# A change to a kernel

A Trainium2 kernel in raw Bass. Each change is traced through the code before it is run; then its result is given, and at the end why.

## The inputs

The reference program's inputs, by name, type and shape:

~~~text
x: float32 [1, 1024, 128]
ctx_1024: float32 [1, 6404, 128]
itok_BxS_0_255: int32 [1, 1024]
L0_attn_key_in: float32 [8, 256, 128]
L0_attn_value: float32 [8, 256, 128]
L0_attn_qkv_w: float32 [384, 128]
L0_attn_qkv_b: float32 [384]
L0_attn_off_w: float32 [32, 128]
L0_attn_lin2_w: float32 [1, 32]
L0_attn_lin2_b: float32 [1]
L0_xattn_Wqkv: float32 [4, 384, 128]
L0_xattn_bqkv: float32 [4, 384]
L0_xattn_Wo: float32 [4, 128, 128]
L0_xattn_bo: float32 [4, 128]
L0_xattn_Wq_c: float32 [4, 128, 128]
L0_xattn_Wkv_c: float32 [4, 256, 128]
L0_xattn_Wo_c: float32 [4, 128, 128]
L0_xattn_Wg: float32 [4, 512, 128]
L0_xattn_Wu: float32 [4, 512, 128]
L0_xattn_Wd: float32 [4, 128, 512]
L0_xattn_n1: float32 [4, 128]
L0_xattn_n2: float32 [4, 128]
L0_xattn_n3: float32 [4, 128]
L0_xattn_nf: float32 [128]
L0_ffn_Wr: float32 [128, 8]
L0_ffn_br: float32 [8]
L0_ffn_W1: float32 [8, 128, 512]
L0_ffn_b1: float32 [8, 512]
L0_ffn_W2: float32 [8, 512, 128]
L0_ffn_b2: float32 [8, 128]
~~~

## The kernel

This version passes the check below. Parts that the changes do not touch are left out, as marked.

~~~python
from contextlib import ExitStack
import numpy as np
import concourse.bass as bass
from concourse import mybir
ALU = mybir.AluOpType
ACT = mybir.ActivationFunctionType
F32 = mybir.dt.float32
BF16 = mybir.dt.bfloat16
I32 = mybir.dt.int32
AX_X = mybir.AxisListType.X
P = 128
T = 1024
D = 128
NT = T // P
CH = 512
NCH = T // CH
TPC = CH // P
WINDOWS = (4, 16, 64, 32)
WH = len(WINDOWS)
WD = D // WH
LAYERS = 4
LN_EXP = "natural_log_exp_and_others"
H = 16
HD = D // H
QUADS = H // 4
# ... lines 26 to 31 left out
FT = F // P
# ... lines 33 to 35 left out
E = 8
# ... lines 37 to 39 left out
MT = MF // P
# ... lines 41 to 46 left out
C_ID, C_MEAN, C_MASKT, C_MASKQ, C_NEGI, C_HM, C_REL = 0, 128, 256, 384, 512, 640, 644
# ... lines 48 to 52 left out
WA_QK, WA_V, WA_BV, WA_SM = 0, 4 * D, 5 * D, 6 * D
# ... lines 54 to 59 left out
WW_Q, WW_K, WW_V, WW_BV, WW_OFF, WW_SM = 0, D, 2 * D, 3 * D, 4 * D, 4 * D + WD
WW_COLS = 4 * D + WD + 4
# ... lines 62 to 64 left out
def attention_steps():
    maxima = []
    for u, (g, c) in enumerate(UNITS):
        mine = []
        for t in range(TPC * c, TPC * (c + 1)):
# ... lines 70 to 72 left out
            width = P * (t % TPC + 1)
# ... lines 74 to 84 left out
    for u, (g, c) in enumerate(UNITS):
        blocks = TPC * (c + 1)
# ... lines 87 to 98 left out
    while maxima or products or outs:
# ... lines 100 to 106 left out
        if products:
# ... lines 108 to 111 left out
            else:
                diag = 0.7 if q[3] >= TPC * UNITS[q[2]][1] else 0.0
# ... lines 114 to 149 left out
def build(nc, x_t, seg_row, seg_col, consts, tables, win_w, mem_t, layer_a, layer_b, router, w1, w2,
# ... lines 151 to 154 left out
    with ctx:
        ps = ctx.enter_context(nc.psum_tensor("ps", [P, 8, CH], F32))
# ... lines 157 to 160 left out
        mask_q = sb("mask_q", [P, P], BF16)
        neg_i = sb("neg_i", [P, P], BF16)
        ident, mean_w = con[:, C_ID:C_ID + P], con[:, C_MEAN:C_MEAN + P]
        head_mask = con[:, C_HM:C_HM + WH]
        rel = con[:, C_REL:C_REL + T]
# ... lines 166 to 187 left out
        max_q = sb("max_q", [P, 2, 4, TPC])
        max_f = sb("max_f", [P, 2, 4, TPC])
        max_s = sb("max_s", [4 * TPC, P])
        max_p = sb("max_p", [4 * TPC, 2, 3, P], BF16)
# ... lines 192 to 197 left out
        def sem(name):
            if name not in names:
                names[name] = pool[len(names)]
            return names[name]
# ... lines 202 to 213 left out
        def chain(eng, name):
            s, n = sem(name), [0]
            def link(ins):
                n[0] += 1
                ins.then_inc(s, 1)
                eng.wait_ge(s, n[0])
            return link
        def chunk(c):
            return slice(c * CH, (c + 1) * CH)
        def tile(t):
            return slice(t * P, (t + 1) * P)
        def norm(tag, src, dst, layer, eps, weight=None, made=None, order=range(NCH)):
            centred, squared, mean_ps, var_ps = (
                sem(tag + x) for x in ("_centred", "_squared", "_mean_ps", "_var_ps"))
            logged, root, ready = (sem(tag + x) for x in ("_logged", "_root", "_ready"))
            x = cen if layer else src
            def on_pe(pe):
                if layer:
                    for i, c in enumerate(order):
# ... lines 233 to 236 left out
                for i, c in enumerate(order):
# ... lines 238 to 240 left out
            def on_act(act):
                for i, c in enumerate(order):
# ... lines 243 to 247 left out
                for i, c in enumerate(order):
                    act.wait_ge(var_ps, i + 1)
                    nc.scalar.activation(rs[:, chunk(c)], ps[:, 6 + c, :], ACT.Ln,
                                         bias=eps).then_inc(logged, 1)
                    act.wait_ge(logged, i + 1)
                    nc.scalar.activation(rs[:, chunk(c)], rs[:, chunk(c)], ACT.Exp,
                                         scale=-0.5).then_inc(root, 1)
            def on_dve(dve):
                if layer:
                    for i, c in enumerate(order):
# ... lines 258 to 261 left out
                for i, c in enumerate(order):
                    dve.wait_ge(root, i + 1)
                    if weight is None:
                        nc.vector.tensor_tensor(dst[:, chunk(c)], x[:, chunk(c)], rs[:, chunk(c)],
                                                ALU.mult).then_inc(ready, 1)
                    else:
                        nc.vector.scalar_tensor_tensor(dst[:, chunk(c)], x[:, chunk(c)], weight,
                                                       rs[:, chunk(c)], ALU.mult, ALU.mult).then_inc(ready, 1)
            return (on_pe, on_act, on_dve, ready) if dst is not None else (on_pe, on_act, root)
        def load_phase(win):
            with phase() as block:
                got, cast = sem("got"), sem("cast")
                @block.sync
                def _(sp):
                    sp.dma_start(x_res[:, :], x_t).then_inc(got, 16)
                    sp.dma_start(con[:, :], consts).then_inc(got, 16)
                    sp.dma_start(win[:, :], win_w).then_inc(loaded, 16)
# ... lines 279 to 295 left out
                def _(dve):
# ... lines 297 to 299 left out
                    nc.vector.tensor_copy(mask_q[:, :], con[:, C_MASKQ:C_MASKQ + P])
                    nc.vector.tensor_copy(neg_i[:, :], con[:, C_NEGI:C_NEGI + P])
            end_phase()
        def segments(v, link):
            v.wait_ge(loaded, 16 * 10)
            link(nc.vector.tensor_copy(seg_q[:, :], seg_i))
            for t in range(NT):
                nc.vector.tensor_scalar(mask_near[:, t, :], tab[:, R_IOTA:R_IOTA + NEAR],
                                        seg_q[:, t:t + 1], NEG, ALU.is_gt, ALU.mult)
# ... lines 309 to 311 left out
            link(nc.vector.tensor_scalar(flag[:, 2:3], flag[:, 0:1], float(NEAR - 1), None, ALU.is_gt))
# ... lines 313 to 315 left out
        def window_phase(win):
            q_m = [big[:, 2 * T * i:2 * T * (i + 1)].bitcast(F32) for i in range(WH)]
            k_t = big[:, 8 * T:10 * T].bitcast(F32)
            v_n = big[:, 10 * T:12 * T].bitcast(F32).rearrange("p (t d) -> p t d", t=NT)
            relu = big[:, 12 * T:14 * T].bitcast(F32)
            prob_q = [big[:, 14 * T + 2 * T * i:16 * T + 2 * T * i].bitcast(F32) for i in range(3)]
            hide = [big[:, (20 + i) * T:(21 + i) * T] for i in range(3)]
            off = big[0:WD, 24 * T:26 * T].bitcast(F32)
            more = parts[:, :, :, :].rearrange("p a b t -> p (a b t)").bitcast(F32).rearrange("p (g n) -> p g n", n=CH)
            more2 = o_n[:, :, :].rearrange("p a b -> p (a b)").rearrange("p (g n) -> p g n", n=CH)
            prob_t = ([prob[:, i // 2, i % 2, :] for i in range(8)] + [more[:, i, :] for i in range(6)]
                      + [more2[:, i, :] for i in range(2)])
            slots = len(prob_t)
            dx = sb("dx", [P, 1 + WH, NT])
            bq_m = sb("bq_m", [P, WH])
            wmax = sb("wmax", [P, 2, WH * NT])
            wbias = sb("wbias", [P, WH * NT])
            wsum = sb("wsum", [P, WH * NT])
            wrec = sb("wrec", [P, WH * NT])
            scale = 2.0 / float(np.sqrt(T))
            units = [(t, i) for t in range(NT) for i in range(WH)]
            with phase() as block:
# ... lines 338 to 344 stand in the diff
                    w = NT - t
                    for b in range(0, w, 4):
                        groups.append((len(groups), n, b, min(4, w - b)))
                by_unit = {n: [g for g in groups if g[1] == n] for n in range(len(units))}
                @block.tensor
                def _(pe):
# ... lines 351 to 379 stand in the diff
                            bank = ps[:, 2 * (n % 2) + b // CH, 0:nn]
                            nc.tensor.matmul(bank, q_m[i][:, tile(t)], k_t[:, t * P + b:t * P + b + nn],
                                             start=True, stop=False)
                            mm = nc.tensor.matmul(bank, neg_i[:, :], hide[n % 3][:, b:b + nn],
                                                  start=False, stop=True)
                        mm.then_inc(s_ps, 1)
                    def turn(n):
                        pe.wait_ge(p_n, n + 1)
                        for g, _, b, cnt in by_unit[n]:
                            if g >= 2:
                                pe.wait_ge(pt_ok, g - 1)
                            for k in range(cnt):
                                mm = nc.tensor.transpose(ps[:, 4 + g % 2, tile(k)],
                                                         prob_q[n % 3][:, tile(b + k)], ident)
                            mm.then_inc(pt_ps, 1)
                    def values(t):
                        if t >= 2:
                            pe.wait_ge(o_ok, t - 1)
                        mine = [by_unit[WH * t + i] for i in range(WH)]
                        pe.wait_ge(pt_ok, mine[-1][-1][0] + 1)
                        for b in range(NT - t):
                            for i in range(WH):
                                g = mine[i][b // 4][0]
                                mm = nc.tensor.matmul(ps[i * WD:(i + 1) * WD, 6 + t % 2, 0:P],
                                                      v_n[:, t + b, i * WD:(i + 1) * WD],
                                                      prob_t[g % slots][:, tile(b % 4)],
# ... lines 406 to 412 stand in the diff
                    for n in range(len(units) + 1):
                        if n + 2 < len(units):
                            scores(n + 2)
                        if n < len(units):
                            turn(n)
                        if n >= WH and n % WH == 0:
                            values(n // WH - 1)
# ... lines 420 to 444 stand in the diff
                    act.wait_ge(z_ps, 1)
# ... lines 446 to 451 stand in the diff
                        act.wait_ge(m_ok, n + 1)
                        if n >= 3:
                            act.wait_ge(pt_ps, by_unit[n - 3][-1][0] + 1)
                        if w > CH:
                            src = ps[:, 2 * (n % 2):2 * (n % 2) + 2, :].rearrange("p a b -> p (a b)")[:, 0:w]
                        else:
                            src = ps[:, 2 * (n % 2), 0:w]
                        nc.scalar.activation(prob_q[n % 3][:, 0:w], src, ACT.Exp, bias=wbias[:, n:n + 1],
                                             scale=scale, accum_out=wsum[:, n:n + 1]).then_inc(p_ok, 1)
                    def take(n):
                        for g, _, b, cnt in by_unit[n]:
                            act.wait_ge(pt_ps, g + 1)
                            if g >= slots:
                                act.wait_ge(o_ps, groups[g - slots][1] // WH + 1)
                            nc.scalar.copy(prob_t[g % slots][:, 0:cnt * P], ps[:, 4 + g % 2, 0:cnt * P]
                                           ).then_inc(pt_ok, 1)
                    for n in range(len(units) + 1):
                        if n < len(units):
                            exps(n)
                        if n >= 1:
                            take(n - 1)
                @block.vector
                def _(dve):
                    link = chain(dve, "dve_step")
                    norm_dve(dve)
# ... lines 477 to 496 stand in the diff
                        dve.wait_ge(s_ps, n + 1)
                        if w > CH:
                            src = ps[:, 2 * (n % 2):2 * (n % 2) + 2, :].rearrange("p a b -> p (a b)")[:, 0:w]
                        else:
                            src = ps[:, 2 * (n % 2), 0:w]
                        link(nc.vector.tensor_reduce(wmax[:, 0, n:n + 1], src, AX_X, ALU.max))
                        nc.vector.tensor_scalar(wbias[:, n:n + 1], wmax[:, 0, n:n + 1], -scale, None,
                                                ALU.mult).then_inc(m_ok, 1)
                    def normalise(n):
                        t, i = units[n]
                        w = T - t * P
                        dve.wait_ge(p_ok, n + 1)
                        link(nc.vector.reciprocal(wrec[:, n:n + 1], wsum[:, n:n + 1]))
                        nc.vector.tensor_scalar(prob_q[n % 3][:, 0:w], prob_q[n % 3][:, 0:w], wrec[:, n:n + 1],
                                                None, ALU.mult).then_inc(p_n, 1)
                    def add_out(t):
                        dve.wait_ge(o_ps, t + 1)
                        nc.vector.tensor_tensor(x_res[:, tile(t)], x_res[:, tile(t)], ps[:, 6 + t % 2, 0:P],
                                                ALU.add).then_inc(o_ok, 1)
# ... lines 516 to 521 stand in the diff
                            add_out((n - 6) // WH)
                    add_out(NT - 1)
            end_phase()
        def self_attention_phase(layer):
            steps = attention_steps()
            scale = HD ** -0.5
            heads = [slice(4 * g, 4 * g + 4) for g in range(QUADS)]
            closed = [s[1] for s in steps if s[0] == "value" and s[4]]
            out_n = {s[2]: s[1] for s in steps if s[0] == "outT"}
            diagonal = [s[1] for s in steps if s[0] == "value" and s[3] >= TPC * UNITS[s[2]][1]]
            with phase() as block:
                wb_ok, proj, roped, took = sem("wb_ok"), sem("proj"), sem("roped"), sem("took")
                part1, part2, part3 = sem("part1"), sem("part2"), sem("part3")
                rest = sem("rest")
                spread = [sem(f"spread{c}") for c in range(NCH)]
                v_ps, v_ok = sem("v_ps"), sem("v_ok")
                ring_in, ring_out = sem("ring_in"), sem("ring_out")
                max_ok = sem("max_ok")
                max_split = sem("max_split")
                max_rows = [sem(f"max_rows{u % 2}") for u in range(len(UNITS))]
                score_in, prob_ok, value_ok = sem("score_in"), sem("prob_ok"), sem("value_ok")
                ot_ok = sem("ot_ok")
                causal_ok = sem("causal_ok")
                turned, taken, made = sem("turned"), sem("taken"), sem("made")
# ... lines 546 to 549 left out
                def _(sp):
                    sp.dma_start(wb[:, :], layer_b[bass.ds(layer, 1), :, :].rearrange("a p n -> (a p) n")
                                 ).then_inc(wb_ok, 16)
                    for c in range(NCH):
                        for want, ready in enumerate((part1, part2, part3)):
# ... lines 555 to 560 left out
                    for u, (g, c) in enumerate(UNITS):
# ... lines 562 to 567 left out
                def _(pe):
                    norm_pe(pe)
                    for c in range(NCH):
                        pe.wait_ge(h_ok, c + 1)
                        for i in range(4):
                            nc.tensor.matmul(ps[:, 4 * c + i, :], wa[:, WA_QK + i * D:WA_QK + (i + 1) * D],
                                             h[:, chunk(c)], start=True, stop=True).then_inc(proj, 1)
                    for c in range(NCH):
                        pe.wait_ge(took, 4)
                        for t in range(TPC):
                            mm = nc.tensor.matmul(ps[:, c, tile(t)], h[:, tile(TPC * c + t)],
# ... lines 579 to 582 left out
                    def turn_output(c):
                        pe.wait_ge(prob_ok, 2 * closed[-1] + 2)
                        pe.wait_ge(ring_out, max(n for u, n in out_n.items() if UNITS[u][1] == c) + 1)
                        for t in range(TPC):
                            mm = nc.tensor.transpose(ps[:, turn_bank[c], tile(t)], o_n[:, TPC * c + t, :],
# ... lines 588 to 590 left out
                    for s in steps:
# ... lines 592 to 597 left out
                        if s[0] == "max":
                            t, parts_, full = s[3:]
                            if c not in ready:
                                pe.wait_ge(spread[c], 16 * 2 * SLOTS)
                                ready.add(c)
                            for j, k0, width, col in parts_:
                                mm = nc.tensor.matmul(ps[:, bank, col:col + width],
                                                      q_x[0:MAX_ROW, c, 4 * g + j, tile(t % TPC)],
# ... lines 606 to 608 left out
                                if not full:
                                    mm = nc.tensor.matmul(ps[:, bank, col + width - P:col + width], id_b[:, :],
                                                          mask_q[:, :], start=False, stop=True)
                            mm.then_inc(ring_in, 1)
                        elif s[0] == "maxT":
                            pe.wait_ge(max_ok, u + 1)
                            nc.tensor.transpose(ps[0:4 * TPC, bank, 0:P],
                                                max_q[:, u % 2, :, :].rearrange("p j t -> p (j t)"), ident
                                                ).then_inc(ring_in, 1)
                        elif s[0] == "outT":
# ... lines 619 to 621 left out
                            for t in range(TPC):
                                mm = nc.tensor.transpose(ps[:, bank, tile(t)], o_t[:, tile(t)], ident)
                            mm.then_inc(ring_in, 1)
                        elif s[0] == "score":
# ... lines 626 to 633 left out
                            for i in range(2):
                                j = 4 * g + 2 * pair + i
                                bank = ps[:, 3 + 2 * (m % 2) + i, 0:width]
                                mm = nc.tensor.matmul(bank, k_x[0:KROWS, kb // TPC, j, tile(kb % TPC)],
# ... lines 638 to 640 left out
                        else:
# ... lines 642 to 644 left out
                            if kb >= TPC * c:
# ... lines 646 to 658 left out
                    for i, c in enumerate((1, 0)):
# ... lines 660 to 665 left out
                def _(act):
# ... lines 667 to 677 left out
                    for s in steps:
                        if s[0] == "score":
# ... lines 680 to 686 left out
                            nc.scalar.activation(prob[:, 2 * (item % 2) + pair, :, 0:width],
                                                 ps[:, b:b + 2, 0:width], ACT.Exp, scale=scale
# ... lines 689 to 695 left out
                    for i, c in enumerate((1, 0)):
# ... lines 697 to 699 left out
                def _(pool_):
# ... lines 701 to 706 left out
                    for s in steps:
                        if s[0] == "score" and s[4] >= TPC * UNITS[s[3]][1]:
# ... lines 709 to 714 left out
                def _(dve):
                    link = chain(dve, "dve_step")
                    norm_dve(dve)
                    def rope(n):
                        c, i = n // 2, n % 2
                        dve.wait_ge(proj, 4 * c + 2 * i + 2)
                        b = wa[:, WA_SM + SM_BQ + 2 * i:WA_SM + SM_BQ + 2 * i + 1]
                        br = wa[:, WA_SM + SM_BQ + 2 * i + 1:WA_SM + SM_BQ + 2 * i + 2]
                        nc.vector.scalar_tensor_tensor(tmp[:, 0, :], ps[:, 4 * c + 2 * i, :], b,
                                                       cos_t[:, chunk(c)], ALU.add, ALU.mult
                                                       ).then_inc(took, 1)
                        nc.vector.scalar_tensor_tensor(tmp[:, 1, :], ps[:, 4 * c + 2 * i + 1, :], br,
                                                       sin_t[:, chunk(c)], ALU.add, ALU.mult
                                                       ).then_inc(took, 1)
                        dve.wait_ge(took, 2 * n + 2)
                        nc.vector.tensor_tensor(qk[:, i, chunk(c)], tmp[:, 0, :], tmp[:, 1, :],
                                                ALU.add).then_inc(roped, 1)
# ... lines 732 to 742 left out
                    bv = wa[:, WA_BV:WA_BV + D].rearrange("p (h d) -> p h d", h=H).unsqueeze(1).broadcast_to([P, TPC, H, HD])
                    for c in range(NCH):
                        dve.wait_ge(v_ps, c + 1)
                        nc.vector.tensor_tensor(v_aug[:, TPC * c:TPC * (c + 1), :, 0:HD],
                                                ps[:, c, :].rearrange("p (t h d) -> p t h d", t=TPC, h=H), bv,
                                                ALU.add).then_inc(v_ok, 1)
                    for s in steps:
# ... lines 750 to 754 left out
                        if s[0] == "max":
# ... lines 756 to 759 left out
                            nc.vector.tensor_reduce(dst[:, u % 2, j0:j0 + len(parts_), t % TPC], src, AX_X,
                                                    ALU.max).then_inc(ring_out, 1)
                            if t % TPC == TPC - 1 and not full and j0 + len(parts_) == 4:
# ... lines 763 to 766 left out
                        elif s[0] == "maxT":
                            if u >= 2:
                                dve.wait_ge(max_rows[u - 2], 48 * (u // 2))
                            src = ps[0:4 * TPC, bank, 0:P]
                            part = [max_p[:, u % 2, k, :] for k in range(3)]
                            link(nc.vector.tensor_scalar(part[0], src, -1.0, None, ALU.mult))
                            nc.vector.scalar_tensor_tensor(max_s[:, :], src, -1.0, part[0],
                                                           ALU.mult, ALU.subtract).then_inc(ring_out, 1)
# ... lines 775 to 778 left out
                        elif s[0] == "outT":
                            src = ps[:, bank, :].rearrange("p (t j d) -> p t j d", t=TPC, j=4)
                            link(nc.vector.reciprocal(den[:, :, :], src[:, :, :, HD]))
                            dst = o_n[:, TPC * c:TPC * (c + 1), 4 * g * HD:4 * (g + 1) * HD].rearrange(
                                "p t (j d) -> p t j d", j=4)
                            nc.vector.tensor_tensor(dst, src[:, :, :, 0:HD],
                                                    den[:, :, :].unsqueeze(3).broadcast_to([P, TPC, 4, HD]),
                                                    ALU.mult).then_inc(ring_out, 1)
                            dve.wait_ge(ring_out, n + 1)
                    dve.wait_ge(wb_ok, 16)
                    for col, n, weight in ((WB_QC, D, SM_N2), (WB_G, 2 * F, SM_N3)):
                        nc.vector.tensor_scalar(wb[:, col:col + n], wb[:, col:col + n],
                                                wb[:, WB_SM + weight:WB_SM + weight + 1], None, ALU.mult)
                    for i, c in enumerate((1, 0)):
                        dve.wait_ge(made, i + 1)
                        nc.vector.scalar_tensor_tensor(x_dec[:, chunk(c)], ps[:, made_bank[c], :],
                                                       wb[:, WB_SM + SM_BO:WB_SM + SM_BO + 1],
                                                       x_dec[:, chunk(c)], ALU.add, ALU.add)
            end_phase()
        def linear_phase(src_n, weight, bias):
            with phase() as block:
                turned, taken, made = sem("turned"), sem("taken"), sem("made")
                @block.tensor
                def _(pe):
                    for c in range(NCH):
                        for t in range(TPC):
                            mm = nc.tensor.transpose(ps[:, c, tile(t)], src_n[:, TPC * c + t, :], ident)
# ... lines 806 to 816 left out
                def _(dve):
                    for c in range(NCH):
                        dve.wait_ge(made, c + 1)
                        if bias is None:
                            nc.vector.tensor_tensor(x_dec[:, chunk(c)], x_dec[:, chunk(c)], ps[:, 2 + c, :], ALU.add)
                        else:
                            nc.vector.scalar_tensor_tensor(x_dec[:, chunk(c)], ps[:, 2 + c, :], bias,
                                                           x_dec[:, chunk(c)], ALU.add, ALU.add)
# ... lines 825 to 832 left out
        def near_phase():
# ... lines 834 to 837 left out
            with phase() as block:
                q_ps, q_ok, kv_ps = sem("q_ps"), sem("q_ok"), sem("kv_ps")
                k_ok, v_ok, d_ok = sem("k_ok"), sem("v_ok"), sem("d_ok")
                sums_q = [den[:, :, :].rearrange("p a b -> p (a b)"), max_f[:, 0, :, :].rearrange("p a b -> p (a b)")]
                s_ps, s_out, e_ok, n_ok = sem("s_ps"), sem("s_out"), sem("e_ok"), sem("n_ok")
                t_ps, t_ok, o_ps = sem("t_ps"), sem("t_ok"), sem("o_ps")
                norm_pe, norm_act, rs_ok = norm("norm", x_dec, None, False, eps6)
                @block.tensor
                def _(pe):
# ... lines 847 to 857 left out
                    def scores(t):
# ... lines 859 to 862 left out
                        nc.tensor.matmul(ps[:, t % 2, :].rearrange("p (h k) -> p h k", h=H), id_b[:, :],
                                         mask_near[:, t, :].unsqueeze(1).broadcast_to([P, H, NEAR]),
                                         start=False, stop=True).then_inc(s_ps, 1)
# ... lines 866 to 872 left out
                    def values(t):
                        pe.wait_ge(t_ok, t + 1)
                        for g in range(QUADS):
                            mm = nc.tensor.matmul(ps[:, 4 + t // TPC, tile(t % TPC)], v_bd[:, g, :],
# ... lines 877 to 892 left out
                def _(act):
                    norm_act(act)
                    def exps(t):
                        act.wait_ge(s_out, t + 1)
                        nc.scalar.activation(e_q[t % 3], e_q[t % 3], ACT.Exp, scale=cross_scale).then_inc(e_ok, 1)
# ... lines 898 to 907 left out
                    for c in range(NCH):
                        act.wait_ge(o_ps, TPC * (c + 1))
                        nc.scalar.copy(o_d[:, chunk(c)], ps[:, 4 + c, :]).then_inc(t_ok, 1)
                @block.gpsimd
                def _(pool_):
                    for t in range(NT):
                        pool_.wait_ge(d_ok, t + 1)
                        e3 = e_q[t % 3].rearrange("p (h k) -> p h k", h=H)
                        nc.gpsimd.tensor_tensor(e3, e3, sums_q[t % 2].unsqueeze(2).broadcast_to([P, H, NEAR]),
                                                ALU.mult).then_inc(n_ok, 1)
                @block.vector
                def _(dve):
# ... lines 920 to 922 left out
                    nc.vector.tensor_tensor(k_bd[:, 0:H * NEAR].rearrange("p (h k) -> p h k", h=H),
                                            k_sb.unsqueeze(1).broadcast_to([P, H, NEAR]),
                                            tab[:, R_HM16:R_HM16 + H].unsqueeze(2).broadcast_to([P, H, NEAR]),
                                            ALU.mult).then_inc(k_ok, 1)
                    nc.vector.tensor_tensor(v_bd, ps[:, 3, 0:D].unsqueeze(1).broadcast_to([P, QUADS, D]),
                                            tab[:, R_VMASK:R_VMASK + QUADS * D].rearrange("p (g n) -> p g n", g=QUADS),
                                            ALU.mult).then_inc(v_ok, 1)
                    for c in range(NCH):
                        dve.wait_ge(q_ps, c + 1)
                        dve.wait_ge(rs_ok, c + 1)
                        nc.vector.tensor_tensor(qc[:, chunk(c)], ps[:, c, :], rs[:, chunk(c)], ALU.mult
                                                ).then_inc(q_ok, 1)
                    def shift(t):
                        dve.wait_ge(s_ps, t + 1)
# ... lines 937 to 941 left out
                        nc.vector.tensor_tensor(e_q[t % 3].rearrange("p (h k) -> p h k", h=H), s3,
                                                m.unsqueeze(2).broadcast_to([P, H, NEAR]),
                                                ALU.subtract).then_inc(s_out, 1)
                    def sums(t):
# ... lines 946 to 949 left out
                        link(nc.vector.tensor_reduce(sums_q[t % 2], e3, AX_X, ALU.add))
# ... lines 951 to 956 left out
                    for c in range(NCH):
                        dve.wait_ge(o_ps, NT + c + 1)
                        nc.vector.tensor_tensor(x_dec[:, chunk(c)], x_dec[:, chunk(c)], ps[:, 6 + c, :], ALU.add)
            end_phase()
        def feed_forward_phase(layer):
# ... lines 962 to 964 left out
            units = [(c, f) for c in range(NCH) for f in range(FT)]
            with phase() as block:
                wa_ok, up, scaled, silu, hid_ok, down = (
                    sem(x) for x in ("wa_ok", "up", "scaled", "silu", "hid_ok", "down"))
# ... lines 969 to 975 left out
                def _(pe):
                    norm_pe(pe)
                    def ups(n):
                        c, f = units[n]
# ... lines 980 to 986 left out
                    def downs(n):
                        c, f = units[n]
# ... lines 989 to 993 left out
                    for n in range(len(units) + 2):
# ... lines 995 to 1006 left out
                def _(dve):
                    def scale(n):
# ... lines 1009 to 1012 left out
                        for i, dst in enumerate((gate[n % 3], up_n[n % 3])):
                            dve.wait_ge(up, 2 * n + 1 + i)
                            nc.vector.tensor_tensor(dst, ps[:, 2 * (n % 3) + i, :], rs[:, chunk(c)],
                                                    ALU.mult).then_inc(scaled, 1)
                    for n in range(len(units) + 1):
                        if n < len(units):
                            scale(n)
                        if n:
# ... lines 1021 to 1023 left out
                            nc.vector.tensor_tensor(hid[:, f, chunk(c)], gate[(n - 1) % 3], up_n[(n - 1) % 3],
                                                    ALU.mult).then_inc(hid_ok, 1)
# ... lines 1026 to 1029 left out
        def far_path():
# ... lines 1031 to 1035 left out
            hide = h[:, 0:P]
# ... lines 1037 to 1044 left out
            def start():
                with phase() as block:
                    q_ps = sem("q_ps")
# ... lines 1048 to 1074 left out
            def block_phase(kb, sums):
                units = [(t, g) for t in range(NT) for g in range(QUADS)]
                with phase() as block:
                    mem_ok, kv_ps, kv_ok, hide_ok = (sem(x) for x in ("mem_ok", "kv_ps", "kv_ok", "hide_ok"))
                    s_ps, s_out, e_ok, t_ps, t_ok, o_ps, o_out = (
                        sem(x) for x in ("s_ps", "s_out", "e_ok", "t_ps", "t_ok", "o_ps", "o_out"))
# ... lines 1081 to 1085 left out
                    def _(pe):
# ... lines 1087 to 1092 left out
                        for n, (t, g) in enumerate(units):
                            pe.wait_ge(hide_ok, t + 1)
# ... lines 1095 to 1098 left out
                            nc.tensor.matmul(ps[:, 2, :].rearrange("p (j k) -> p j k", j=4), id_b[:, :],
                                             hide_b.unsqueeze(1).broadcast_to([P, 4, KEYS]), start=False,
                                             stop=True).then_inc(s_ps, 1)
# ... lines 1102 to 1112 left out
                            for j in range(4):
                                col = (4 * g + j) * HD
# ... lines 1115 to 1118 left out
                    def _(act):
                        if sums:
                            for n in range(len(units)):
                                act.wait_ge(s_out, n + 1)
                                nc.scalar.activation(e_far, e_far, ACT.Exp, scale=cross_scale).then_inc(e_ok, 1)
# ... lines 1124 to 1128 left out
                    def _(dve):
# ... lines 1130 to 1140 left out
                        for n, (t, g) in enumerate(units):
                            if g == 0:
# ... lines 1143 to 1146 left out
                                if n:
                                    dve.wait_ge(s_ps, n)
                                nc.vector.tensor_scalar(hide_b, hide, NEG, None, ALU.mult).then_inc(hide_ok, 1)
                            dve.wait_ge(s_ps, n + 1)
# ... lines 1151 to 1166 left out
                            if g == QUADS - 1:
                                dve.wait_ge(o_ps, n + 1)
                                nc.vector.tensor_tensor(o_n[:, t, :], o_n[:, t, :], ps[:, 4, 0:D],
                                                        ALU.add).then_inc(o_out, 1)
# ... lines 1171 to 1195 left out
        units = [(c, e, f) for c in range(NCH) for e in range(E) for f in range(MT)]
        EARLY = 16
        early_h = big[:, 16 * T:32 * T].bitcast(F32).rearrange("p (n t) -> p n t", n=EARLY)
        def route_phase():
            small = cen[:, 0:14 * NT * E].rearrange("p (n t e) -> p n t e", n=14, t=NT)
            prob_e, best, cand, one1, one2, rest, chosen, gates_s, gates_f, r1 = (small[:, i] for i in range(10))
            col = lambda i: small[:, 10, i, :]
# ... lines 1203 to 1215 left out
            with phase() as block:
                l_ps, l_ok, e_ok = sem("l_ps"), sem("l_ok"), sem("e_ok")
                added, up, silu = sem("added"), sem("up"), sem("silu")
                norm_pe, norm_act, norm_dve, n_ok = norm("norm", x_dec, h, False, eps6, nf_col[:, 0:1])
                ln_pe, ln_act, ln_dve, h_ok = norm("ln", x_res, h, True, eps5, None, added)
                got = sem("got")
                parts_ok, t_ps, t_ok, r_ps, r_out = (sem(x) for x in ("parts_ok", "t_ps", "t_ok", "r_ps", "r_out"))
                g_ok, gt_ps = sem("g_ok"), sem("gt_ps")
# ... lines 1224 to 1276 left out
                def _(act):
# ... lines 1278 to 1281 left out
                    for n in range(EARLY):
                        c, e, f = units[n]
                        act.wait_ge(up, n + 1)
                        col = RT_B1 + e * MT + f
                        nc.scalar.activation(early_h[:, n, :], ps[:, 4 + n % 4, :], ACT.Silu,
                                             bias=rt[:, col:col + 1]).then_inc(silu, 1)
                @block.vector
                def _(dve):
# ... lines 1290 to 1292 left out
                    for c in range(NCH):
                        dve.wait_ge(n_ok, c + 1)
                        nc.vector.tensor_tensor(x_res[:, chunk(c)], x_res[:, chunk(c)], h[:, chunk(c)],
                                                ALU.add).then_inc(added, 1)
# ... lines 1297 to 1372 left out
        def experts_phase():
            act_h = [early_h[:, n, :] if n < EARLY else prob[:, n % 3, 0, :] for n in range(len(units))]
            gated = [prob[:, i, 1, :] for i in range(3)]
            with phase() as block:
                up, gate_ps, gate_used, silu, hid_ok, down, done, stored = (
                    sem(x) for x in ("up", "gate_ps", "gate_used", "silu", "hid_ok", "down", "done", "stored"))
# ... lines 1379 to 1416 left out
                def _(act):
                    for n in range(EARLY, len(units)):
# ... lines 1419 to 1422 left out
                        col = RT_B1 + e * MT + f
# ... lines 1424 to 1426 left out
                def _(dve):
                    for n, (c, e, f) in enumerate(units):
# ... lines 1429 to 1433 left out
                        nc.vector.tensor_tensor(gated[n % 3], act_h[n], ps[:, 3 + (n // MT) % 2, :],
                                                ALU.mult).then_inc(hid_ok, 1)
                        if e == E - 1 and f == MT - 1:
                            dve.wait_ge(down, n + 1)
                            nc.vector.tensor_tensor(x_res[:, chunk(c)], x_res[:, chunk(c)], ps[:, 6 + c, :],
                                                    ALU.add).then_inc(done, 1)
            end_phase()
        def decoder_input_phase():
            with phase() as block:
                filled = sem("filled")
# ... lines 1444 to 1461 left out
        win = wb[:, 0:WW_COLS]
# ... lines 1463 to 1512 left out
def layout(v):
    a = {k: np.asarray(x) for k, x in v.items()}
    con, tab = constants()
    col = lambda x: np.asarray(x).reshape(-1, 1)
    wide = lambda x: np.broadcast_to(np.asarray(x).reshape(1, -1), (P, np.size(x)))
    win = np.zeros((P, WW_COLS), np.float32)
# ... lines 1519 to 1568 left out
~~~

## The check

Each version is built for the chip and then run in the instruction-level simulator with its race detector on. The run must end, and the outputs must be finite and agree with the reference within bounds. A version can fail by a data race, a semaphore race, a deadlock, NaN or inf, wrong values, a read of memory that it has not written, or a refusal by the build. The simulator fills memory that was never written with NaN and refuses most reads of bytes that still belong to an earlier tile. The race detector takes semaphore waits and drains, with what follows from them, as order. Queue order serves between TensorE's matmuls and transposes, except in the row-tile case below; on another engine it does not order a compute instruction's write after an earlier compute instruction's read, whatever the distance. It also counts as data races, when nothing orders them, two engines on one PSUM bank and 32-partition quadrant, reads included; two matmuls from different row tiles of one tiling mode into one bank and quadrant; and two Pool instructions in which different Q7 cores both read or both write the same 16 partitions, the cores being counted from each operand's start partition. A wait on an engine's compute instruction covers its earlier compute instructions. Most reads of SBUF or PSUM bytes last written under another tensor's name are refused, padding included.

## Change 1, to the kernel above

~~~diff
--- before.py
+++ after.py
@@ -338,7 +338,8 @@
                 proj, proj_out = sem("proj"), sem("proj_out")
                 relu_ok, off_ps, off_ok, z_ps, dx_ok = (sem(x) for x in ("relu_ok", "off_ps", "off_ok", "z_ps", "dx_ok"))
                 norm_pe, norm_act, norm_dve, h_ok = norm("norm", x_res, h, True, eps5)
-                hide_ok, s_ps, p_ok, p_n = sem("hide_ok"), sem("s_ps"), sem("p_ok"), sem("p_n")
+                hide_ok = [sem("hide_even"), sem("hide_odd")]
+                s_ps, p_ok, p_n, q_act = sem("s_ps"), sem("p_ok"), sem("p_n"), sem("q_act")
                 m_ok, pt_ps, pt_ok, o_ps, o_ok = (sem(x) for x in ("m_ok", "pt_ps", "pt_ok", "o_ps", "o_ok"))
                 groups = []
                 for n, (t, i) in enumerate(units):
@@ -351,29 +352,31 @@
                     norm_pe(pe)
                     pe.wait_ge(h_ok, NCH)
                     pe.wait_ge(loaded, 16 * 10)
-                    for j, col in enumerate((WW_K, WW_Q)):
+                    def project(j, col):
                         for c in range(NCH):
                             nc.tensor.matmul(ps[:, 2 * j + c, :], win[:, col:col + D], h[:, chunk(c)],
                                              start=True, stop=True).then_inc(proj, 1)
-                    for c in range(NCH):
-                        for t in range(TPC):
-                            mm = nc.tensor.matmul(ps[:, 4 + c, tile(t)], h[:, tile(TPC * c + t)],
-                                                  win[:, WW_V:WW_V + D], start=True, stop=True)
-                        mm.then_inc(proj, 1)
+                    project(0, WW_K)
                     for c in range(NCH):
                         pe.wait_ge(relu_ok, c + 1)
                         nc.tensor.matmul(ps[0:WD, 6 + c, :], win[:, WW_OFF:WW_OFF + WD], relu[:, chunk(c)],
                                          start=True, stop=True).then_inc(off_ps, 1)
+                    project(1, WW_Q)
                     pe.wait_ge(off_ok, NCH)
                     for t in range(NT):
                         mm = nc.tensor.matmul(ps[:, 6, t:t + 1], off[:, tile(t)],
                                               win[0:WD, WW_SM + 2:WW_SM + 3], start=True, stop=True)
                     mm.then_inc(z_ps, 1)
+                    for c in range(NCH):
+                        for t in range(TPC):
+                            mm = nc.tensor.matmul(ps[:, 4 + c, tile(t)], h[:, tile(TPC * c + t)],
+                                                  win[:, WW_V:WW_V + D], start=True, stop=True)
+                        mm.then_inc(proj, 1)
                     def scores(n):
                         t, i = units[n]
                         if n >= 2:
                             pe.wait_ge(p_ok, n - 1)
-                        pe.wait_ge(hide_ok, n + 1)
+                        pe.wait_ge(hide_ok[n % 2], n // 2 + 1)
                         w = T - t * P
                         for b in range(0, w, CH):
                             nn = min(CH, w - b)
@@ -406,7 +409,8 @@
                                                       start=(b == 0), stop=(b == NT - t - 1),
                                                       tile_position=(0, i * WD))
                         mm.then_inc(o_ps, 1)
-                    pe.wait_ge(proj_out, 7)
+                    pe.wait_ge(proj_out, 5)
+                    pe.wait_ge(q_act, 2)
                     pe.wait_ge(dx_ok, 1)
                     scores(0)
                     scores(1)
@@ -420,25 +424,19 @@
                 @block.gpsimd
                 def _(pool_):
                     pool_.wait_ge(dx_ok, 1)
-                    for n, (t, i) in enumerate(units):
+                    for n in range(1, len(units), 2):
+                        t, i = units[n]
                         w = T - t * P
                         if n >= 3:
                             pool_.wait_ge(s_ps, n - 2)
                         nc.gpsimd.tensor_scalar(hide[n % 3][:, 0:w], rel[:, 0:w], dx[:, 1 + i, t:t + 1], None,
-                                                ALU.is_gt).then_inc(hide_ok, 1)
+                                                ALU.is_gt).then_inc(hide_ok[1], 1)
                 @block.scalar
                 def _(act):
                     norm_act(act)
                     for c in range(NCH):
                         act.wait_ge(h_ok, c + 1)
                         nc.scalar.activation(relu[:, chunk(c)], h[:, chunk(c)], ACT.Relu).then_inc(relu_ok, 1)
-                    act.wait_ge(proj, 4)
-                    act.wait_ge(proj_out, 1)
-                    for i in range(WH):
-                        for c in range(NCH):
-                            ins = nc.scalar.activation(q_m[i][:, chunk(c)], ps[:, 2 + c, :], ACT.Identity,
-                                                       bias=bq_m[:, i:i + 1], scale=head_mask[:, i:i + 1])
-                        ins.then_inc(proj_out, 1)
                     act.wait_ge(off_ps, NCH)
                     for c in range(NCH):
                         ins = nc.scalar.copy(off[:, chunk(c)], ps[0:WD, 6 + c, :]).then_inc(off_ok, 1)
@@ -446,6 +444,13 @@
                     nc.scalar.activation(dx[:, 0, :], ps[:, 6, 0:NT], ACT.Sigmoid,
                                          bias=win[:, WW_SM + 3:WW_SM + 4]).then_inc(z_ps, 1)
                     nc.scalar.preload_act_table_set(LN_EXP)
+                    act.wait_ge(proj, 4)
+                    act.wait_ge(proj_out, 1)
+                    for i in range(2):
+                        for c in range(NCH):
+                            ins = nc.scalar.activation(q_m[i][:, chunk(c)], ps[:, 2 + c, :], ACT.Identity,
+                                                       bias=bq_m[:, i:i + 1], scale=head_mask[:, i:i + 1])
+                        ins.then_inc(q_act, 1)
                     def exps(n):
                         t, i = units[n]
                         w = T - t * P
@@ -477,20 +482,34 @@
                     segments(dve, link)
                     link(nc.vector.tensor_scalar(bq_m[:, :], head_mask, win[:, WW_SM:WW_SM + 1], None, ALU.mult))
                     dve.wait_ge(proj, 2)
-                    link(nc.vector.tensor_scalar(k_t[:, :], ps[:, 0:2, :].rearrange("p a b -> p (a b)"),
-                                                 win[:, WW_SM + 1:WW_SM + 2], None, ALU.add))
-                    nc.vector.tensor_copy(bq_m[:, :], bq_m[:, :]).then_inc(proj_out, 1)
-                    dve.wait_ge(proj, 6)
-                    bv = win[:, WW_BV:WW_BV + D].unsqueeze(1).broadcast_to([P, TPC, D])
-                    for c in range(NCH):
-                        nc.vector.tensor_tensor(v_n[:, TPC * c:TPC * (c + 1), :],
-                                                ps[:, 4 + c, :].rearrange("p (t d) -> p t d", t=TPC), bv,
-                                                ALU.add).then_inc(proj_out, 1)
+                    nc.vector.tensor_scalar(k_t[:, :], ps[:, 0:2, :].rearrange("p a b -> p (a b)"),
+                                            win[:, WW_SM + 1:WW_SM + 2], None, ALU.add).then_inc(proj_out, 1)
+                    def mask_q(i):
+                        nc.vector.tensor_scalar(q_m[i][:, :], ps[:, 2:4, :].rearrange("p a b -> p (a b)"),
+                                                head_mask[:, i:i + 1], bq_m[:, i:i + 1], ALU.mult, ALU.add
+                                                ).then_inc(proj_out, 1)
+                    dve.wait_ge(proj, 4)
+                    mask_q(2)
                     dve.wait_ge(z_ps, 2)
                     for i in range(WH):
                         link(nc.vector.tensor_scalar(dx[:, 1 + i, :], dx[:, 0, :], float(T), float(WINDOWS[i]),
                                                      ALU.mult, ALU.add))
                     nc.vector.tensor_copy(dx[:, 0, :], dx[:, 1, :]).then_inc(dx_ok, 1)
+                    def hide_keys(n):
+                        t, i = units[n]
+                        w = T - t * P
+                        if n >= 3:
+                            dve.wait_ge(s_ps, n - 2)
+                        nc.vector.tensor_scalar(hide[n % 3][:, 0:w], rel[:, 0:w], dx[:, 1 + i, t:t + 1], None,
+                                                ALU.is_gt).then_inc(hide_ok[0], 1)
+                    hide_keys(0)
+                    mask_q(3)
+                    dve.wait_ge(proj, 6)
+                    bv = win[:, WW_BV:WW_BV + D].unsqueeze(1).broadcast_to([P, TPC, D])
+                    for c in range(NCH):
+                        nc.vector.tensor_tensor(v_n[:, TPC * c:TPC * (c + 1), :],
+                                                ps[:, 4 + c, :].rearrange("p (t d) -> p t d", t=TPC), bv,
+                                                ALU.add).then_inc(proj_out, 1)
                     def maxima(n):
                         t, i = units[n]
                         w = T - t * P
@@ -516,6 +535,8 @@
                     for n in range(len(units) + 1):
                         if n < len(units):
                             maxima(n)
+                        if n % 2 == 0 and n + 2 < len(units):
+                            hide_keys(n + 2)
                         if n >= 1:
                             normalise(n - 1)
                         if n >= 6 and (n - 6) % WH == 0:
~~~

### Trace

1. The hunks in order:
 - Semaphores: `hide_ok` becomes a list of two, and `q_act` is new.
 - Tensor engine: the projections are split by `project(j, col)`. K goes to banks 0-1, then the offsets to banks 6-7, Q to banks 2-3, z to bank 6 and V to banks 4-5. `scores` waits on `hide_ok[n % 2]` for `n // 2 + 1`.
 - Tensor engine before the unit loop: `proj_out` 7 becomes 5, plus `q_act` 2.
 - Pool: only odd `n` write `hide[n % 3]`, incrementing `hide_ok[1]`.
 - Scalar: four Identity passes over `q_m` become two (`i` = 0, 1), moved after the Sigmoid and table preload, and they increment `q_act`.
 - Vector: K add increments `proj_out` directly. `mask_q(2)` and `mask_q(3)` read banks 2-3. `hide_keys` writes even `n`. The V add moves later.
 - Vector loop: `hide_keys(n + 2)` is called on even `n`.

2. Do the `proj` counts still match? K gives 1-2, Q gives 3-4, V gives 5-6, all from the Tensor engine. Vector waits 2 before K, 4 before `mask_q(2)` and 6 before V. Scalar waits 4 before Q. Every threshold names the right matmuls.

3. Do `proj_out` counts match? Increments are K add (1), `mask_q(2)` (2), `mask_q(3)` (3) and V twice (4, 5), all on Vector. `pe.wait_ge(proj_out, 5)` is their total. `q_act` receives one increment per `i`, on the second chunk's instruction, so 2; a wait on it covers the first-chunk instructions too. No semaphore here has two unordered incrementers. `z_ps` is raised to 1 by the Tensor engine and to 2 by Scalar only after `act.wait_ge(z_ps, 1)`.

4. Can the new order deadlock? The Tensor engine does K, then waits `relu_ok`, which Scalar raises after `h_ok` alone. Offsets raise `off_ps` to 2; Scalar copies them and raises `off_ok` to 2; z follows after Q. Scalar's Sigmoid waits on `z_ps` 1. Its `proj` 4 precedes z in the Tensor queue, and `proj_out` 1 needs only K. Vector's `z_ps` 2 then comes, and `proj` 6 comes from V, which needs nothing from Vector. The setup drains.

5. Does the hide split count correctly? Even `n` = 0, 2, 4 give `hide_ok[0]` = 1, 2, 3, and odd `n` = 1, 3, 5 give `hide_ok[1]` = 1, 2, 3. `scores(n)` asks `n // 2 + 1`, which fits both. The last units are 30 (needs 16) and 31 (needs 16): 16 even and 16 odd instructions exist.
 `scores(2)` at trip n=0 needs `hide_keys(2)`, which Vector issues after `maxima(0)`; that needs `s_ps` 1 from `scores(0)`. `scores(0)` and `scores(1)` need only `hide_keys(0)` and Pool's n=1. At the Vector trip n=28, `hide_keys(30)` waits `s_ps` 28, already passed by `maxima(28)`. No cycle appears.

6. Are the hide slots reused safely across two engines? Slot 0 is written by Vector for n=0, by Pool for n=3 after `s_ps` 1, and by Vector for n=6 after `s_ps` 4. `s_ps` 1 ends `scores(0)`, which itself waited for the first write. So both the earlier write and the earlier reads are ordered, and the same holds for slots 1 and 2.

7. New operands: `mask_q(i)` uses one PSUM tensor input, 1024 wide, and two `[P, 1]` scalars `head_mask` and `bq_m`. Both are fp32 by the defaults seen, and the output is SBUF; one tensor input from PSUM is allowed. `bq_m` was completed by `link`. The name `mask_q` is also an SBUF tensor, but the `def` lies inside the vector function and shadows it only there. `hide_keys` reads `dx[:, 1 + i, ...]` after linked writes, and Pool waits `dx_ok`.

8. Banks 4-7: V to 4-5 follows `h_ok`. z to bank 6 follows `off_ok` 2, so Scalar's offset copies are complete. `turn` writes banks 4-5 after `proj_out` 5, which includes both V reads. `values(0)` writes bank 6 long after the Sigmoid, whose completion reached Vector through `z_ps` 2 and the Tensor engine through `dx_ok`. These accesses are held apart.

9. Banks 2-3 now have two readers. Scalar reads `ps[:, 2 + c, :]` on all 128 partitions for `i` = 0, 1. Vector reads `ps[:, 2:4, :]` on all partitions in `mask_q(2)` and `mask_q(3)`. The Trainium skill's PSUM page states that two engines in the same bank and quadrant at once raise a collision, a ScalarE read with a VectorE read included. What orders the two engines?

10. Scalar before its Identity passes: `act.wait_ge(proj, 4)` is the Tensor engine's count, and `act.wait_ge(proj_out, 1)` is met by the K add. `mask_q(2)` is increment 2, so Scalar may start while it runs. The earlier waits `off_ps` and `z_ps` 1 lead back to the Tensor engine, whose matmuls wait only on norm, `relu_ok` and `off_ok`, none of which comes after `mask_q(2)`. So `mask_q(2)` is not ordered before Scalar's reads.
 In the other direction, `mask_q(2)` waits only for `proj` 4, so Scalar's passes are not ordered before it.

11. `mask_q(3)`: Vector has passed `z_ps` 2, which Scalar's Sigmoid raises before the table preload and the Identity passes. That wait covers nothing after the Sigmoid. `hide_keys(0)` has no wait at n=0. Vector waits nowhere on `q_act`; only the Tensor engine does, before `scores(0)`. So `mask_q(3)` and Scalar's four reads of banks 2 and 3 are unordered too. Both engines go from the same event through short work, four small linked ops plus one pass against a table load, so real overlap is also plausible.

12. The old code had Scalar alone reading banks 2-3 for all four heads, so this pair is new. Afterwards the Tensor engine's write to banks 2-3 in `scores(1)` waits `q_act` 2 and `proj_out` 5, which covers both readers, so only the reader pair is open.

13. Weighing: counts, slots, operands and progress all hold. The unordered Scalar/Vector reads of banks 2 and 3 stand on every schedule, since no wait exists in either direction, and the check counts same-bank reads by two engines as a data race. The forecast is a data race in the form of a PSUM bank conflict between the Identity passes and `mask_q(2)` or `mask_q(3)`, met before any output is compared.

Verdict before the run: it fails with a data race (chance of passing: 4 in 100).

### Result

The version failed with a data race.

~~~text
PsumBankConflict: PSUM bank conflict (core 0): Activation READ(ps) and the earlier DVE READ(ps) both use PSUM bank 2, partitions 0-31, and nothing orders them: the earlier instruction is DVE instruction #27 and engine Activation is only synchronized with DVE instructions through #26.
Prior Instruction I-1012 : DVE TensorScalarPtr wait:S[phase_sem0]>=4 out=[dt.float32@big_set+2048:[[16384, 128], [1, 1024]]] in=[dt.float32@ps_set+1024:[[4096, 128], [1, 1024]], dt.float32@con_set+642:[[1671, 128], [1, 1]], dt.float32@bq_m_set+2:[[4, 128], [1, 1]]] op0=AluOpType.mult reverse0=False op1=AluOpType.add reverse1=False apply_transpose=False is_tensor_scalar_addr=False is_scalar_tensor_tensor=False is_tensor_tensor_scan=False negate_second_output=False  update:S[phase_sem1]++1
Current Instruction I-747 : ACT Activation wait:S[phase_sem1]>=1 out=[dt.float32@big_set:[[16384, 128], [1, 512]]] in=[dt.float32@ps_set+1024:[[4096, 128], [1, 512]], dt.float32@bq_m_set:[[4, 128], [1, 1]], dt.float32@con_set+640:[[1671, 128], [1, 1]], 0] func=ActivationFunctionType.Identity 
~~~

## Trying a fix

Steps 9 to 11 already found this fault. The message's DVE instruction #27 is `mask_q(2)`, waiting for 4, and the Activation READ waits `phase_sem1` 1, hence #26, the K add. A repair must order Scalar's passes after `mask_q(2)` and `mask_q(3)` after them; two waits suffice.

~~~diff
--- before.py
+++ after.py
@@ -446,5 +446,5 @@
                     nc.scalar.preload_act_table_set(LN_EXP)
                     act.wait_ge(proj, 4)
-                    act.wait_ge(proj_out, 1)
+                    act.wait_ge(proj_out, 2)
                     for i in range(2):
                         for c in range(NCH):
@@ -504,4 +504,5 @@
                                                 ALU.is_gt).then_inc(hide_ok[0], 1)
                     hide_keys(0)
+                    dve.wait_ge(q_act, 2)
                     mask_q(3)
                     dve.wait_ge(proj, 6)
~~~

Count 2 of `proj_out` ends `mask_q(2)` before Scalar reads banks 2-3, and `q_act` 2 ends both heads' passes before `mask_q(3)`. No cycle forms: `mask_q(2)` needs only Tensor work, and Scalar's passes need nothing from Vector after it. Totals 5 and 2 stay. The hide slots and the late V add recount cleanly. What remains is a second fault resting on left-out lines, which seems unlikely. Chance of passing: 93 in 100.

The patched version passed the check.

The run confirms that the two waits order both reader pairs, that no deadlock follows, and that the check finds no second fault. The patched version was not run on a chip. It cures the fault and keeps the split of the four heads, but gives up any overlap between Scalar's passes and `mask_q(2)` or `mask_q(3)`. The run does not prove either wait alone. The order chosen is not the only one, although the text before the run says that a repair must take it: by the printed lines, `dve.wait_ge(q_act, 2)` before `mask_q(2)`, with Scalar still waiting for `proj_out` 1, would put both Vector passes after Scalar's passes (not run).

## Why change 1 failed

The check states the deciding rule: two engines on one PSUM bank and 32-partition quadrant need an order between them, reads included. Before the change Scalar alone read the Q projections in banks 2-3 and made all four `q_m`, so the same two Scalar waits were enough.

By the Trainium skill's PSUM page, read against read also raises `PSUM_COLLISION` and returns wrong data, so on a chip the results are at risk whenever the reads overlap (not run).

The trace in hindsight. The forecast was right. Steps 10 and 11 decide it, and their finding holds for both Vector passes.

False or loose steps:
- Step 4, "V, which needs nothing from Vector": V reads `h`, gated by `h_ok`; nothing later from Vector is needed.
- Step 10, "wait only on norm, `relu_ok` and `off_ok`": `pe.wait_ge(loaded, 16 * 10)` is also there, and does not change the finding.
- Step 11, "four small linked ops plus one pass": the `tensor_copy` raising `dx_ok` also stands before `mask_q(3)`.

Steps 4 and 10 lean on left-out norm lines. The fp32 operands of step 7 are printed in the message. The counts of steps 2, 3, 5 and 6 hold on recount, and the patched version, which keeps them, passed.

To carry over. When part of one engine's PSUM reads is moved to another engine, check that some wait, direct or through other engines, orders the two readers wherever they share a bank and quadrant, since a shared wait on the producer orders neither against the other.
